# A change to a kernel

A Trainium2 kernel in raw Bass. Each change is traced through the code before it is run; then its result is given, and at the end why.

## The inputs

From the reference program:

~~~python
kernel_name = 'mk_xattn_ffn_d1_seqx_r2_d386d2'
~~~

The reference program's inputs, by name, type and shape:

~~~text
x: float32 [1, 4096, 512]
ctx_2048: float32 [1, 3202, 1024]
mask_BxS2_if0: int32 [1, 3202]
L0_xattn_W_in: float32 [512, 512]
L0_xattn_b_in: float32 [512]
L0_xattn_g_res: float32 [512]
L0_xattn_g_init: float32 [1024]
L0_ffn_w1: float32 [512, 2048]
L0_ffn_b1: float32 [2048]
L0_ffn_w2: float32 [2048, 512]
L0_ffn_b2: float32 [512]
~~~

## The kernel

This version passes the check below. Parts that the changes do not touch are left out, as marked.

~~~python
import math
from contextlib import ExitStack
import concourse.bass as bass
from concourse import mybir
ALU = mybir.AluOpType
ACT = mybir.ActivationFunctionType
F32 = mybir.dt.float32
F32R = mybir.dt.float32r
BF16 = mybir.dt.bfloat16
I32 = mybir.dt.int32
U32 = mybir.dt.uint32
P = 128
S, D, HID = 4096, 512, 2048
CTX, DG = 3202, 1024
TI = 4
GR = P * TI
NG = S // GR
NT = S // P
K = D // P
M = HID // P
XR = 16
SR = 4
R = 4
BLK = P * R
HIST = 16
HP = HIST // R
NB = 7
NA = 2
STEP = BLK - HIST
# ... lines 30 to 32 left out
STORED = 16
MJ = 26
WCH = 8
WC = 2048
# ... lines 37 to 41 left out
B_COEF = math.exp(-0.001)
CREDIT = 2
ONE = 1
def wait_apart(engine, sem, value):
    engine.wait_ge(sem, value)
    engine.nop(nofuse=True)
class Tally:
# ... lines 49 to 54 left out
    def looped(self, i, first, per):
        self.entered, self.per = self.n, per
        self.base = (i - first) * per
# ... lines 58 to 61 left out
def xattn_ffn(nc, x, ctx, mask, w_in, b_in, g_res, g_init, w1, b1, w2, b2, out):
# ... lines 63 to 70 left out
    table = nc.dram_tensor("scan_table", [NB * STEP, D], F32, kind="Internal").ap()
    es = ExitStack()
    with es:
        def sb(name, shape, dt=F32):
            return es.enter_context(nc.sbuf_tensor(name, shape, dt))
# ... lines 76 to 78 left out
        KB = 1024
        SLAB = HEAD + (16 + 8 + 8 + 8 + 2 + 8 + 8 + 8 + 4) * KB
        slab = sb("slab", [P, SLAB // 4])
# ... lines 82 to 94 left out
        xt_hi = place("xt_hi", [P, K, GR], F32R, 8 * KB)
        xt_lo = place("xt_lo", [P, K, GR], F32R, 8 * KB)
        win_hi = place("win_hi", [P, K, D], F32R, offset=w_lo_at + 6 * WC * 4)
        win_lo = place("win_lo", [P, K, D], F32R, offset=w_lo_at + 7 * WC * 4)
# ... lines 99 to 107 left out
        cl = place("cl", [P, R, D], F32, 8 * KB)
# ... lines 109 to 112 left out
        oh_p = place("oh_p", [P, MJ, P], BF16, offset=w_hi_at + 5 * WC * 4)
        win_raw = place("win_raw", [P, K, D], F32, offset=w_hi_at + 4 * WC * 4)
        early_at = [x_next_at]
        def early(name, shape, dt=F32):
            t = place(name, shape, dt, offset=early_at[0])
            n = 2 if dt == BF16 else 4
            for v in shape[1:]:
                n *= v
            early_at[0] += -(-n // 32) * 32
            assert early_at[0] <= x_next_at + 8 * KB
            return t
        oh_q = early("oh_q", [P, MJ, NT], BF16)
        ch_all = place("ch_all", [P, R, D], F32, offset=x_cur_at)
        cl_next = place("cl_next", [P, R, D], F32, offset=w_lo_at + 5 * WC * 4)
        ch_next = place("ch_next", [P, R, D], F32, offset=w_hi_at)
        def xa(t):
            return (xa_odd if t // 8 % 2 else xa_even)[:, t % 8, :]
        b_in_b = sb("b_in_b", [P, D])
        b2_b = sb("b2_b", [P, D])
        g_init_b = sb("g_init_b", [P, D])
        ident = sb("ident", [P, P])
        tri = early("tri", [P, P])
# ... lines 135 to 141 stand in the diff
        st_a = sb("st_a", [P, 2, 6])
        mv_a = sb("mv_a", [P, XR, 2])
        va_a = sb("va_a", [P, 2])
        ra = sb("ra", [P, XR])
        mr_a = sb("mr_a", [P, 2])
        na_bias = sb("na_bias", [P, XR])
        st_b = sb("st_b", [P, TI, 6])
        mv_b = sb("mv_b", [P, TI, 2])
        va_b = sb("va_b", [P, TI])
        rb = sb("rb", [P, TI])
        ss_h = sb("ss_h", [P, R])
        ss_l = sb("ss_l", [P, R])
        ss_h_next = sb("ss_h_next", [P, R])
# ... lines 155 to 160 stand in the diff
        cum_f = early("cum_f", [P, 3, MJ])
        one_row = early("one_row", [P, MJ])
        cum_i = early("cum_i", [P, 3, MJ], I32)
        ia = early("ia", [P, MJ], I32)
        ib = early("ib", [P, MJ], I32)
# ... lines 166 to 173 stand in the diff
        plug_f = early("plug_f", [P, NG, TI])
        plug = sb("plug", [P, NT], I32)
        idx = sb("idx", [P, TI], I32)
        def bank(name):
            return es.enter_context(nc.psum_tensor(name, [P, 512], F32))
        t_bank = [bank(f"t_bank{i}") for i in range(2)]
        h_bank = [bank(f"h_bank{i}") for i in range(2)]
        acc = [bank(f"acc{i}") for i in range(TI)]
        first_bank = [t_bank[0], t_bank[1], acc[2]]
        p_bank = [acc[0], acc[1], h_bank[1]]
# ... lines 184 to 188 left out
        x1_stored = [sem(f"x1_stored{i}") for i in range(SR)]
# ... lines 190 to 196 left out
        table_stored = sem("table_stored")
# ... lines 198 to 204 left out
        onehots = sem("onehots")
# ... lines 206 to 229 left out
        rc_ready = sem("rc_ready")
        scaled = sem("scaled")
# ... lines 232 to 248 left out
        def _(sp):
            sp.dma_start(xa(0), x_v[0, :, 0, :]).then_inc(xa_loaded[0], 16)
            for i in range(2):
                c = slice(i * D // 2, (i + 1) * D // 2)
                sp.dma_start(win_raw[:, :, c], win_v[:, :, c]).then_inc(win_loaded[i], 16)
            wait_apart(sp, mask_cleared, 1)
            full = CTX // MJ
            sp.dma_start(mask_i[0:full, :], mask_v[0:full * MJ].rearrange("(p j) -> p j", j=MJ)).then_inc(mask_loaded, 16)
            sp.dma_start(mask_i[full:full + 1, 0:CTX - full * MJ],
                         mask_v[full * MJ:CTX].rearrange("(p j) -> p j", p=1)).then_inc(mask_loaded, 16)
            def load_tile(t):
                sp.dma_start(xa(t), x_v[t // TI, :, t % TI, :]).then_inc(xa_loaded[t % XR], 16)
            def load_first_rows(dst, cols, loaded):
                p = ZEROS // R
                n = R - ZEROS % R
                sp.dma_start(dst[p:p + 1, R - n:R, :], ctx_v[0:n, cols].rearrange("(p j) d -> p j d", p=1))\
                    .then_inc(loaded, 16)
                sp.dma_start(dst[p + 1:P, :, :], ctx_v[n:BLK - ZEROS, cols].rearrange("(p j) d -> p j d", j=R))\
                    .then_inc(loaded, 16)
            def block_rows(b):
                return ctx_v[bass.ds(block_start(b), BLK), :].rearrange("(p j) d -> p j d", j=R)
            def load_low_half(b):
                sp.dma_start(cl[:], block_rows(b)[:, :, 0:D]).then_inc(cl_loaded, 16)
            def load_high_half(b, j):
                wait_apart(sp, sq_done, R * b + j - 1)
                sp.dma_start(ch[:, j % 2, :], block_rows(b)[:, j, D:DG]).then_inc(ch_loaded[j % 2], 16)
            def store_block(b, src):
                wait_apart(sp, block_ready, b + 1)
                sp.dma_start(table[bass.ds(STEP * b, STEP), :].rearrange("(p j) d -> p j d", j=R),
                             src[HP:P, :, :]).then_inc(table_stored, 16)
            def load_w1(q):
                c = slice(q * D, (q + 1) * D)
                sp.dma_start(w_raw[:, 0:K, c], w1_v[:, :, c]).then_inc(w1_loaded[q], 16)
            def load_w2(c):
# ... lines 283 to 288 stand in the diff
                wait_apart(sp, x1_stored[t % SR], 16 * (t // SR + 1))
            sp.sem_inc(table_stored, STORED)
            for t in range(1, 8):
                load_tile(t)
            wait_apart(sp, zeroed, 2)
            load_first_rows(ch_all, slice(D, DG), ch_all_loaded)
            load_tile(8)
            load_first_rows(cl, slice(0, D), cl_loaded)
            load_tile(9)
            sp.dma_start(ch_next[:], block_rows(1)[:, :, D:DG]).then_inc(ch_next_loaded, 16)
            sp.dma_start(cl_next[:], block_rows(1)[:, :, 0:D]).then_inc(cl_next_loaded, 16)
            for t in range(NT):
                if t > 0:
                    store_x1(t - 1)
                if t + 10 < NT:
# ... lines 304 to 333 stand in the diff
            def group(g, scan, more, prep):
                if scan:
                    b = NA + g
                    load_high_half(b, 2)
                    load_high_half(b, 3)
                if prep:
                    wait_apart(sp, x_cur_ready, g + 1)
                    sp.dma_start(x_next[:], x1_dram[g + 1, :, :, :]).then_inc(x_next_loaded, 16)
                if scan:
                    store_block(b, cl)
                if more:
                    wait_apart(sp, table_stored, STORED + 16 * (NA + g + 1))
                    load_high_half(NA + g + 1, 0)
                    load_high_half(NA + g + 1, 1)
                    load_low_half(NA + g + 1)
                for i in range(TI):
                    wait_apart(sp, acc_read, NT + TI * g + i + 1)
                    sp.dma_start(out_v[g, :, i, :], x_cur[:, i, :]).then_inc(out_stored, 16)
            with sp.Fori(0, NB - NA - 1) as g:
                group(g, True, True, True)
            group(NB - NA - 1, True, False, True)
            with sp.Fori(NB - NA, NG - 1) as g:
                group(g, False, False, True)
            group(NG - 1, False, False, False)
            wait_apart(sp, out_stored, 16 * TI * NG)
            wait_apart(sp, table_stored, STORED + 16 * NB)
        @block.gpsimd
        def _(pool):
            own = Tally(pool_self)
            def step(ins):
                wait_apart(pool, pool_self, own.inc(ins))
# ... lines 365 to 374 left out
            pool.iota(iota_p[:], [[1, P]], base=0, channel_multiplier=0,
                      allow_small_or_imprecise_dtypes=True).then_inc(consts_made, 1)
            pool.memset(neg_half[:], -0.5).then_inc(pool_self, 1)
            own.n += 1
            def band_part(q):
                step(pool.affine_select(out=band[:], in_=band[:], compare_op=ALU.not_equal, fill=A ** (R * q),
                                        base=q + 1, pattern=[[-1, P]], channel_multiplier=1))
            def scales(t0, n):
                u = slice(t0 % XR, t0 % XR + n)
                wait_apart(pool, mv_a_ready, t0 + n)
                step(pool.tensor_scalar(va_a[:, 0:n], mv_a[:, u, 1], 1.0 + RMS_EPS, LN_EPS * RMS_EPS, ALU.mult, ALU.add))
                step(pool.tensor_tensor(ra[:, u], va_a[:, 0:n], neg_half[:, 0:n], ALU.pow))
                step(pool.tensor_tensor(mr_a[:, 0:n], mv_a[:, u, 0], ra[:, u], ALU.mult))
                pool.tensor_scalar(na_bias[:, u], mr_a[:, 0:n], -1.0, 1.0, ALU.mult, ALU.mult).then_inc(ra_ready, n)
            def low_w1(q, k, high_ready):
                pool.wait_ge(w_hi_done, high_ready)
                r = slice(q * D, (q + 1) * D)
                pool.tensor_tensor(w_lo[:, k, r], w_raw[:, k, r], w_hi[:, k, r].bitcast(F32),
                                   ALU.subtract).then_inc(w1_ready, 1)
            def low_w2(c, q, high_ready):
                pool.wait_ge(w_hi_done, high_ready)
# ... lines 396 to 407 stand in the diff
            def gather_indices(g):
                step(pool.tensor_copy(idx[:], plug[:, bass.ds(TI * g, TI)]))
            def add_bias(i):
                step(pool.tensor_tensor(x_next[:, i, :], x_next[:, i, :], b_in_b[:], ALU.add))
            def add_context(g, i, blocks):
                rows = table[0:STEP * blocks, :]
                pool.indirect_dma_start(x_next[:, i, :], None, rows, bass.IndirectOffsetOnAxis(
                    ap=idx[:, i:i + 1].bitcast(U32), axis=0), compute_op=ALU.add).then_inc(gathered[i], 16)
            def group_scale(g):
                wait_apart(pool, mv_b_ready, TI * (g + 1))
                step(pool.tensor_scalar(va_b[:], mv_b[:, :, 1], LN_EPS, 1.0, ALU.add, ALU.mult))
# ... lines 419 to 479 stand in the diff
                if prep:
                    gather_indices(g + 1)
                    pool.wait_ge(x_next_loaded, 16 * (g + 2))
                    for i in range(TI):
                        add_bias(i)
                if first:
                    for q in range(4):
                        low_w2(2, q, 6)
                if prep:
                    blocks = NA + g + 1 if scan else NB
                    wait_apart(pool, table_stored, STORED + 16 * blocks)
                    for i in range(TI):
                        add_context(g + 1, i, blocks)
                    group_scale(g + 1)
            for g in range(NB - NA):
                group(g, True, True)
            with pool.Fori(NB - NA, NG - 1) as g:
                own.looped(g, NB - NA, 1 + TI + 1)
                group(g, False, True)
            own.left(NG - 1 - (NB - NA))
            group(NG - 1, False, False)
        @block.scalar
        def _(act):
# ... lines 503 to 506 left out
            def load_w1(q):
                c = slice(q * D, (q + 1) * D)
                act.dma_start(w_raw[:, 0:K, c], w1_v[:, :, c]).then_inc(w1_loaded[q], 16)
# ... lines 510 to 512 left out
            def high_w1(q):
                c = slice(q * D, (q + 1) * D)
                act.wait_ge(w1_loaded[q], 16)
                act.activation(w_hi[:, 0:K, c], w_raw[:, 0:K, c], ACT.Copy).then_inc(w_hi_done, 1)
            def high_w2(c):
                act.wait_ge(w2_loaded[c], 16)
                act.activation(w_hi[:, 4 + c, :], w_raw[:, 4 + c, :], ACT.Copy).then_inc(w_hi_done, 1)
# ... lines 520 to 522 left out
            def tile_norm(t):
# ... lines 524 to 527 left out
                act.activation(n_rows[:, t % TI, :], xa(t), ACT.Identity, bias=na_bias[:, u:u + 1],
                               scale=ra[:, u:u + 1]).then_inc(n_ready, 1)
            def tile_high(t):
                act.wait_ge(t_done, t + 1)
                if t >= HB:
                    act.wait_ge(h_used, t - HB + 1)
                act.activation(h_hi[:, t % HB, :], first_bank[t % 3][:], ACT.Copy).then_inc(t_hi, 1)
            def squares(j, high, rows, sum_h, sum_l):
# ... lines 536 to 547 stand in the diff
                               ACT.Copy).then_inc(t_hi, 1)
            tile_norm(0)
            act.wait_ge(g_res_loaded, 16)
            for k in range(K):
                act.wait_ge(win_t, k + 1)
                act.activation(win_hi[:, k, :], acc[k][:], ACT.Copy, scale=g_res_c[:, k:k + 1]).then_inc(win_hi_done, 1)
            tile_high(0)
            tile_norm(1)
            for v, src in ((g_init_b, g_init[0:D]), (b_in_b, b_in), (b2_b, b2)):
                act.dma_start(v[:], src.rearrange("(a n) -> a n", a=1).to_broadcast([P, D])).then_inc(small_loaded, 16)
            act.dma_start(b1_c[:], b1.rearrange("(m p) -> p m", p=P),
                          allow_slow_non_contiguous=True).then_inc(small_loaded, 16)
            tile_high(1)
            tile_norm(2)
            for t in range(NT):
                if t + 2 < NT:
# ... lines 564 to 575 stand in the diff
                        act.wait_ge(cl_loaded, 32)
                    squares(t - 5, ch_all[:, t - 5, :], cl, ss_h, ss_l)
                if 9 <= t <= 12:
                    if t == 9:
# ... lines 580 to 597 stand in the diff
                    transposed_high(0, 0)
                    transposed_high(0, 1)
                if t == 31:
                    transposed_high(0, 2)
                    transposed_high(0, 3)
            act.wait_ge(small_loaded, 16 * 4)
            def group(g, scan, prep):
                first = isinstance(g, int) and g == 0
                for m in range(M):
                    act.wait_ge(ffn1_done, M * g + m + 1)
                    if prep and m == M - 1:
                        transposed_high(g + 1, 0)
                        transposed_high(g + 1, 1)
                    act.wait_ge(h_used, NT + M * g + m - HB + 1)
# ... lines 612 to 626 stand in the diff
                        if m == 7:
                            for j in range(SR):
                                act.wait_ge(x1_stored[j], 16 * NT // SR)
                            high_w2(2)
                        if m == 8:
                            high_w1(3)
                        if m == 10:
                            high_w2(3)
# ... lines 635 to 638 left out
            with act.Fori(1, NB - NA) as g:
                own.looped(g, 1, R)
                group(g, True, True)
            own.left(NB - NA - 1)
            with act.Fori(NB - NA, NG - 1) as g:
# ... lines 644 to 646 left out
        def _(pe):
            pe.wait_ge(consts_made, 4)
            for k in range(K):
                pe.wait_ge(win_loaded[k // 2], 16)
                for c in range(K):
                    ins = nc.tensor.transpose(acc[k][:, c * P:(c + 1) * P], win_raw[:, c, k * P:(k + 1) * P], ident[:])
                ins.then_inc(win_t, 1)
            def transpose_first(t):
                pe.wait_ge(n_ready, t + 1)
                if t >= 3:
                    pe.wait_ge(t_lo, t - 2)
                elif t == 2:
                    pe.wait_ge(win_lo_done, K)
                for k in range(K):
                    ins = nc.tensor.transpose(first_bank[t % 3][:, k * P:(k + 1) * P],
                                              n_rows[:, t % TI, k * P:(k + 1) * P], ident[:])
                ins.then_inc(t_done, 1)
            def split_product(dst, a_hi, a_lo, b_hi, b_lo, first, final):
                nc.tensor.matmul(dst, a_hi, b_hi, start=first, stop=False)
                nc.tensor.matmul(dst, a_hi, b_lo, start=False, stop=False)
                return nc.tensor.matmul(dst, a_lo, b_hi, start=False, stop=final)
            def project(t):
                pe.wait_ge(t_lo, t + 1)
                if t >= 3:
                    pe.wait_ge(acc_read, t - 2)
                for k in range(K):
                    c = slice(k * P, (k + 1) * P)
                    if t == 0:
                        pe.wait_ge(win_hi_done, k + 1)
                        pe.wait_ge(win_lo_done, k + 1)
                    ins = split_product(p_bank[t % 3][:], h_hi[:, t % HB, c], h_lo[:, t % HB, c],
                                        win_hi[:, k, :], win_lo[:, k, :], k == 0, k == K - 1)
                ins.then_inc(h_used, 1)
            def carry(b, rows, dst):
                pe.wait_ge(l3_ready, b + 1)
                nc.tensor.matmul(dst, band[:], rows[:, R - 1, :], start=True, stop=True).then_inc(carried, 1)
# ... lines 683 to 685 left out
            def count_positions():
                pe.wait_ge(onehots, 3)
                for j in range(MJ):
                    ins = nc.tensor.matmul(h_bank[0][:, 0:NT], oh_p[:, j, :], oh_q[:, j, :], start=(j == 0), stop=(j == MJ - 1))
                ins.then_inc(counted, 1)
            def count_before():
                pe.wait_ge(cnt_ready, 1)
                nc.tensor.matmul(h_bank[0][:, 64:64 + NG], tri[:], row_tot[:], start=True, stop=True)
                nc.tensor.matmul(h_bank[0][:, 96:96 + NG], ones[:], row_tot[:], start=True, stop=True).then_inc(cnt_summed, 1)
            def transpose_second(g, i):
                pe.wait_ge(n_b_ready, TI * g + i + 1)
                pe.wait_ge(t_lo, NT + TI * g + i - 1)
                for k in range(K):
                    ins = nc.tensor.transpose(t_bank[i % 2][:, k * P:(k + 1) * P], n_rows[:, i, k * P:(k + 1) * P], ident[:])
# ... lines 700 to 708 stand in the diff
                    mask_totals()
# ... lines 710 to 720 stand in the diff
                    transpose_second(0, 1)
                if t == 31:
                    transpose_second(0, 2)
                    transpose_second(0, 3)
                project(t)
            pe.wait_ge(acc_read, NT - 2)
            pe.wait_ge(block_ready, NA)
            def ffn1(g, m):
# ... lines 729 to 734 left out
                if m == 0:
                    pe.wait_ge(t_hi, NT + TI * (g + 1))
                    pe.wait_ge(t_lo, NT + TI * (g + 1))
                for k in range(K):
                    c = slice(m * P, (m + 1) * P)
                    ins = split_product(h_bank[m % 2][:], w_hi[:, k, c], w_lo[:, k, c], xt_hi[:, k, :], xt_lo[:, k, :],
                                        k == 0, k == K - 1)
                ins.then_inc(ffn1_done, 1)
            def ffn2(g, m):
                pe.wait_ge(h_split, ONE + M * g + m + 1)
                if m == 0:
                    pe.wait_ge(acc_read, NT + TI * g)
# ... lines 747 to 751 left out
                for i in range(TI):
                    s = slice(i * P, (i + 1) * P)
                    ins = split_product(acc[i][:], h_hi[:, m % HB, s], h_lo[:, m % HB, s], w_hi[:, c, r], w_lo[:, c, r],
# ... lines 755 to 758 left out
            def group(g, scan, prep):
                for m in range(M):
# ... lines 761 to 766 left out
                    if scan and m == 6:
                        carry(NA + g, cl, t_bank[0][:])
# ... lines 769 to 773 left out
            with pe.Fori(0, NB - NA) as g:
                group(g, True, True)
            with pe.Fori(NB - NA, NG - 1) as g:
# ... lines 777 to 779 left out
        def _(dve):
            own = Tally(dve_self)
            def step(ins):
                dve.wait_ge(dve_self, own.inc(ins))
            dve.memset(mask_i[:], 0).then_inc(mask_cleared, 1)
            step(dve.memset(one_row[:], 1.0))
            dve.sem_inc(h_split, ONE)
            def tile_stats(t):
                dve.wait_ge(xa_loaded[t % XR], 16 * (t // XR) + 16)
                wait_apart(dve, dve_self, own.inc(dve.bn_stats(st_a[:, t % 2, :], xa(t))))
                dve.bn_aggr(mv_a[:, t % XR, :], st_a[:, t % 2, :]).then_inc(mv_a_ready, 1)
# ... lines 791 to 797 left out
            def scan_row(b, rows, j):
                if j == 1:
                    dve.wait_ge(scaled, R * b + R)
                ins = dve.scalar_tensor_tensor(rows[:, j, :], rows[:, j - 1, :], A, rows[:, j, :], ALU.mult, ALU.add)
                if j == R - 1:
                    ins.then_inc(l3_ready, 1)
                else:
                    step(ins)
            def add_carry(b, carry, rows, js):
                if 0 in js:
                    dve.wait_ge(carried, b + 1)
                for j in js:
                    ins = dve.scalar_tensor_tensor(rows[:, j, :], carry, A ** (j + 1), rows[:, j, :], ALU.mult, ALU.add)
                if R - 1 in js:
                    ins.then_inc(block_ready, 1)
            def bits(out_, in_, a, op0, b=None, op1=None):
                if op1 is None:
                    step(dve.tensor_scalar(out_, in_, a, None, op0))
                else:
                    step(dve.tensor_scalar(out_, in_, a, b, op0, op1))
            def mask_parts():
# ... lines 819 to 822 left out
                step(dve.tensor_copy(part_f[:], part_i[:]))
                for v in range(3):
                    step(dve.tensor_tensor_scan(cum_f[:, v, :], one_row[:], part_f[:, v, :], 0.0, ALU.mult, ALU.add))
                dve.tensor_copy(part_f[:, :, 0], cum_f[:, :, MJ - 1]).then_inc(tot_ready, 1)
            def mask_positions():
                dve.wait_ge(tot_summed, 1)
                step(dve.tensor_tensor(cum_f[:], cum_f[:], h_bank[0][:, 64:67].unsqueeze(2).to_broadcast([P, 3, MJ]), ALU.add))
                step(dve.tensor_copy(cum_i[:], cum_f[:]))
            def mask_carries():
                bits(ia[:], cum_i[:, 0, :], 11, ALU.logical_shift_right)
                step(dve.tensor_tensor(ib[:], cum_f[:, 1, :], ia[:], ALU.add))
                bits(ia[:], ib[:], 11, ALU.logical_shift_right)
                step(dve.tensor_tensor(ic[:], cum_f[:, 2, :], ia[:], ALU.add))
                bits(cum_i[:, 2, :], ic[:], 22, ALU.logical_shift_left)
                bits(cum_i[:, 1, :], ib[:], LOW, ALU.bitwise_and, 11, ALU.logical_shift_left)
                bits(cum_i[:, 0, :], cum_i[:, 0, :], LOW, ALU.bitwise_and)
                step(dve.tensor_tensor(ia[:], cum_i[:, 0, :], cum_i[:, 1, :], ALU.bitwise_or))
                step(dve.tensor_tensor(ia[:], ia[:], cum_i[:, 2, :], ALU.bitwise_or))
            def mask_places():
                step(dve.tensor_copy(fa[:], ia[:]))
                step(dve.tensor_scalar(fa[:], fa[:], -1.0, None, ALU.add))
                step(dve.tensor_scalar(fb[:], fa[:], 0.0, float(S), ALU.is_lt, ALU.mult))
# ... lines 845 to 851 stand in the diff
                bits(ic[:], ia[:], TI - 1, ALU.bitwise_and)
                step(dve.tensor_tensor(ib[:], ib[:], ic[:], ALU.bitwise_or))
                step(dve.tensor_copy(pos_q[:], ib[:]))
# ... lines 855 to 864 stand in the diff
                    dve.wait_ge(win_hi_done, k + 1)
                    dve.scalar_tensor_tensor(win_lo[:, k, :], acc[k][:], g_res_c[:, k:k + 1], win_hi[:, k, :].bitcast(F32),
                                             ALU.mult, ALU.subtract).then_inc(win_lo_done, 1)
            def count_rows():
                dve.wait_ge(counted, 1)
                step(dve.tensor_scalar(cnt[:].rearrange("p g i -> p (g i)"), h_bank[0][:, 0:NT], 1.0, None, ALU.min))
                for i in range(1, TI):
                    step(dve.tensor_tensor(cnt[:, :, i], cnt[:, :, i], cnt[:, :, i - 1], ALU.add))
                dve.tensor_copy(row_tot[:], cnt[:, :, TI - 1]).then_inc(cnt_ready, 1)
            def finish_plug():
                dve.wait_ge(cnt_summed, 1)
                step(dve.tensor_copy(grp[:], h_bank[0][:, 96:96 + NG]))
                step(dve.tensor_tensor_scan(fa[:, 0:NG], one_row[:, 0:NG], grp[:], -1.0, ALU.mult, ALU.add))
                step(dve.tensor_tensor(fa[:, 0:NG], fa[:, 0:NG], grp[:], ALU.subtract))
                step(dve.tensor_tensor(fa[:, 0:NG], fa[:, 0:NG], h_bank[0][:, 64:64 + NG], ALU.add))
                step(dve.tensor_tensor(plug_f[:], cnt[:], fa[:, 0:NG].unsqueeze(2).to_broadcast([P, NG, TI]), ALU.add))
                dve.tensor_scalar(plug[:], plug_f[:].rearrange("p g i -> p (g i)"), 0.0, float(OFF), ALU.max, ALU.add).then_inc(plug_ready, 1)
# ... lines 882 to 886 left out
            def second_norm(g, i):
                dve.wait_ge(mv_b_ready, TI * (g + 1))
                dve.wait_ge(rb_ready, g + 1)
                if isinstance(g, int) and g == 0:
                    dve.wait_ge(t_done, NT - TI + i + 1)
                else:
                    dve.wait_ge(t_done, NT + TI * g)
                dve.tensor_scalar(n_rows[:, i, :], x_next[:, i, :], mv_b[:, i, 0:1], rb[:, i:i + 1],
                                  ALU.subtract, ALU.mult).then_inc(n_b_ready, 1)
            def transposed_low(g, i):
                dve.wait_ge(t_hi, NT + TI * g + i + 1)
                dve.tensor_tensor(xt_lo[:, :, i * P:(i + 1) * P], t_bank[i % 2][:].rearrange("p (k r) -> p k r", k=K),
                                  xt_hi[:, :, i * P:(i + 1) * P].bitcast(F32), ALU.subtract).then_inc(t_lo, 1)
# ... lines 900 to 908 stand in the diff
            tile_stats(5)
            for t in range(NT):
                if t > 0:
# ... lines 912 to 918 stand in the diff
                if t == 5:
                    mask_carries()
                if t == 6:
                    mask_places()
                if t == 7:
                    mask_rows()
                if t == 8:
                    one_hots_q()
                if t == 9:
# ... lines 928 to 953 stand in the diff
                if t == 29:
                    for i in range(TI):
                        second_norm(0, i)
                if t == 30:
                    transposed_low(0, 0)
                    transposed_low(0, 1)
                if t == 31:
                    transposed_low(0, 2)
                    transposed_low(0, 3)
            tile_add(NT - 1)
            def group(g, scan, prep):
                first = isinstance(g, int) and g == 0
                for m in range(M):
# ... lines 967 to 970 left out
                    dve.wait_ge(h_used, NT + M * g + m - HB + 1)
                    dve.tensor_tensor(h_lo[:, m % HB, :], g_f32[:], h_hi[:, m % HB, :].bitcast(F32),
                                      ALU.subtract).then_inc(h_split, 1)
                    if scan and m == 5:
                        for j in range(1, R):
                            scan_row(NA + g, cl, j)
                    if scan and m == 7:
                        add_carry(NA + g, t_bank[0][:], cl, range(R))
                    if first and m == 10:
                        dve.wait_ge(w_hi_done, 7)
                        for k in range(K):
# ... lines 982 to 984 left out
                    if first and m == 11:
# ... lines 986 to 1000 left out
                for i in range(TI):
                    if i < TI - 1:
                        dve.wait_ge(acc_done, (TI - 1) * g + i + 1)
                    else:
                        dve.wait_ge(h_used, NT + M * (g + 1))
                    dve.tensor_tensor(x_cur[:, i, :], acc[i][:], x_cur[:, i, :], ALU.add).then_inc(acc_read, 1)
            group(0, True, True)
            with dve.Fori(1, NB - NA) as g:
                own.looped(g, 1, R - 2 + TI)
                group(g, True, True)
            own.left(NB - NA - 1)
            with dve.Fori(NB - NA, NG - 1) as g:
                own.looped(g, NB - NA, TI)
                group(g, False, True)
            own.left(NG - 1 - (NB - NA))
# ... lines 1016 to 1019 left out
def kernel(**inputs):
# ... lines 1021 to 1030 left out
    for i, (shape, dtype) in enumerate(_OUTS):
        dt = _mybir.dt.from_np(_np.dtype(dtype))
        args.append(nc.dram_tensor(f"out_{i}_dram", shape, dt, kind="ExternalOutput").ap())
# ... lines 1034 to 1036 left out
~~~

## The check

Each version is built for the chip and then run in the instruction-level simulator with its race detector on. The run must end, and the outputs must be finite and agree with the reference within bounds. A version can fail by a data race, a semaphore race, a deadlock, NaN or inf, wrong values, a read of memory that it has not written, or a refusal by the build. The simulator fills memory that was never written with NaN and refuses most reads of bytes that still belong to an earlier tile.

## Change 1, to the kernel above

~~~diff
--- before.py
+++ after.py
@@ -135,7 +135,6 @@
         ones = early("ones", [P, P])
         band = sb("band", [P, P])
         iota_p = early("iota_p", [P, P])
-        iota_b = early("iota_b", [P, P], BF16)
         b1_c = sb("b1_c", [P, M])
         g_res_c = sb("g_res_c", [P, K])
         neg_half = sb("neg_half", [P, TI])
@@ -155,6 +154,7 @@
         ss_l_next = sb("ss_l_next", [P, R])
         ss = sb("ss", [P, R])
         rc = sb("rc", [P, R])
+        rc_next = sb("rc_next", [P, R])
         mask_i = early("mask_i", [P, MJ], I32)
         part_i = early("part_i", [P, 3, MJ], I32)
         part_f = early("part_f", [P, 3, MJ])
@@ -166,8 +166,8 @@
         ic = early("ic", [P, MJ], I32)
         fa = early("fa", [P, MJ])
         fb = early("fb", [P, MJ])
-        pos_p = early("pos_p", [P, MJ], BF16)
-        pos_q = early("pos_q", [P, MJ], BF16)
+        pos_p = early("pos_p", [P, MJ])
+        pos_q = early("pos_q", [P, MJ])
         cnt = early("cnt", [P, NG, TI])
         row_tot = early("row_tot", [P, NG])
         grp = early("grp", [P, NG])
@@ -283,6 +283,8 @@
                 sp.dma_start(w_raw[:, 4 + c, :].rearrange("p (m n) -> p m n", m=4), w2_v[c, :, :, :])\
                     .then_inc(w2_loaded[c], 16)
             def store_x1(t):
+                if t >= SR:
+                    wait_apart(sp, x1_stored[t % SR], 16 * (t // SR))
                 wait_apart(sp, acc_read, t + 1)
                 sp.dma_start(x1_dram[t // TI, :, t % TI, :], xa(t)).then_inc(x1_stored[t % SR], 16)
             def wait_x1(t):
@@ -304,30 +306,30 @@
                     if t + 10 >= XR:
                         wait_x1(t + 10 - XR)
                     load_tile(t + 10)
-                if t == 16:
-                    store_block(0, cl)
-                if t == 18:
+                if t == 17:
                     wait_apart(sp, plug_ready, 1)
                     for j in range(TI):
                         wait_x1(j)
                     sp.dma_start(x_next[:], x1_dram[0, :, :, :]).then_inc(x_next_loaded, 16)
-                if t == 20:
+                if t == 18:
+                    store_block(0, cl)
+                if t == 22:
                     wait_apart(sp, table_stored, STORED + 16)
+                    store_block(1, cl_next)
+                if t == 23:
                     load_low_half(NA)
-                if t == 21:
-                    store_block(1, cl_next)
-                if t == 22:
+                if t == 24:
                     load_high_half(NA, 0)
                     load_high_half(NA, 1)
                 if t == 26:
+                    load_w1(1)
+                if t == 29:
                     wait_apart(sp, table_stored, STORED + 16 * 2)
                     load_w2(1)
-                if t == 28:
-                    load_w1(2)
-                if t == 30:
-                    load_w1(3)
             store_x1(NT - 1)
+            load_w1(2)
             load_w2(2)
+            load_w1(3)
             load_w2(3)
             for t in range(NT - SR, NT):
                 wait_x1(t)
@@ -396,12 +398,12 @@
                 r = slice(q * D, (q + 1) * D)
                 pool.tensor_tensor(w_lo[:, 4 + c, r], w_raw[:, 4 + c, r], w_hi[:, 4 + c, r].bitcast(F32),
                                    ALU.subtract).then_inc(w2_ready, 1)
-            def context_scale(b, sum_h, sum_l):
+            def context_scale(b, sum_h, sum_l, out_):
                 pool.wait_ge(sq_done, R * b + R)
                 step(pool.tensor_tensor(ss[:], sum_h[:], sum_l[:], ALU.add))
                 step(pool.tensor_scalar(ss[:], ss[:], 1.0 / DG, RMS_EPS, ALU.mult, ALU.add))
-                step(pool.tensor_tensor(rc[:], ss[:], neg_half[:], ALU.pow))
-                pool.tensor_scalar(rc[:], rc[:], B_COEF, 1.0, ALU.mult, ALU.mult).then_inc(rc_ready, 1)
+                step(pool.tensor_tensor(ss[:], ss[:], neg_half[:], ALU.pow))
+                pool.tensor_scalar(out_[:], ss[:], B_COEF, 1.0, ALU.mult, ALU.mult).then_inc(rc_ready, 1)
             def times_g_init(b, j, rows):
                 pool.wait_ge(sq_done, R * b + j + 1)
                 pool.tensor_tensor(rows[:, j, :], rows[:, j, :], g_init_b[:], ALU.mult).then_inc(g_scaled, 1)
@@ -419,61 +421,57 @@
                 pool.tensor_tensor(rb[:], va_b[:], neg_half[:], ALU.pow).then_inc(rb_ready, 1)
             pool.memset(cl[:], 0.0).then_inc(zeroed, 1)
             pool.memset(ch_all[:], 0.0).then_inc(zeroed, 1)
-            scales(0, 1)
-            scales(1, 1)
-            scales(2, 2)
+            for t in range(4):
+                scales(t, 1)
             for q in range(HP):
                 band_part(q)
             pool.sem_inc(consts_made, 1)
             scales(4, 2)
             for t in range(NT):
-                if t % 2 == 0 and t + 6 < NT:
-                    scales(t + 6, 2)
                 if t == 5:
                     pool.wait_ge(small_loaded, 16 * 4)
                 if 5 <= t <= 8:
                     times_g_init(0, t - 5, cl)
                 if t == 8:
-                    context_scale(0, ss_h, ss_l)
+                    context_scale(0, ss_h, ss_l, rc)
                 if 9 <= t <= 12:
                     times_g_init(1, t - 9, cl_next)
                 if t == 12:
-                    context_scale(1, ss_h_next, ss_l_next)
-                if t in (13, 14):
-                    for k in (0, 1):
-                        low_w1(0, 2 * (t - 13) + k, 1)
-                if t in (16, 17):
-                    for q in (0, 1):
-                        low_w2(0, 2 * (t - 16) + q, 2)
-                if t == 19:
+                    context_scale(1, ss_h_next, ss_l_next, rc_next)
+                if t == 18:
                     pool.wait_ge(plug_ready, 1)
                     gather_indices(0)
                     pool.wait_ge(x_next_loaded, 16)
-                if t in (20, 21):
-                    add_bias(2 * (t - 20))
-                    add_bias(2 * (t - 20) + 1)
-                if t == 23:
-                    wait_apart(pool, table_stored, STORED + 16 * 2)
-                    for i in range(TI):
-                        add_context(0, i, 2)
-                if t in (26, 27):
-                    for k in (0, 1):
-                        low_w1(1, 2 * (t - 26) + k, 3)
+                if t in (19, 20):
+                    add_bias(2 * (t - 19))
+                    add_bias(2 * (t - 19) + 1)
+                if t % 2 == 0 and t + 6 < NT:
+                    scales(t + 6, 2)
+            wait_apart(pool, table_stored, STORED + 16 * 2)
+            for i in range(TI):
+                add_context(0, i, 2)
+            for k in range(K):
+                low_w1(0, k, 1)
             group_scale(0)
             for q in range(4):
-                low_w2(1, q, 4)
+                low_w2(0, q, 2)
             def group(g, scan, prep):
+                first = isinstance(g, int) and g == 0
+                if first:
+                    for k in range(K):
+                        low_w1(1, k, 3)
+                    for q in range(4):
+                        low_w2(1, q, 4)
                 if scan:
                     for j in range(R):
                         times_g_init(NA + g, j, cl)
-                    context_scale(NA + g, ss_h, ss_l)
+                    context_scale(NA + g, ss_h, ss_l, rc)
                 pool.wait_ge(n_b_ready, TI * (g + 1))
                 if not isinstance(g, int) or g > 0:
                     pool.wait_ge(out_stored, 16 * TI * g)
                 for i in range(TI):
                     ins = pool.tensor_tensor(x_cur[:, i, :], x_next[:, i, :], b2_b[:], ALU.add)
                 ins.then_inc(x_cur_ready, 1)
-                first = isinstance(g, int) and g == 0
                 if first:
                     for k in range(K):
                         low_w1(2, k, 5)
@@ -536,12 +534,12 @@
                 v = own.inc(act.activation(high, high, ACT.Square, accum_out=sum_h[:, j:j + 1]))
                 act.wait_ge(act_self, v)
                 act.activation(high, rows[:, j, :], ACT.Square, accum_out=sum_l[:, j:j + 1]).then_inc(sq_done, 1)
-            def scale_rows(b, rows, js):
+            def scale_rows(b, rows, by, js):
                 if 0 in js:
                     act.wait_ge(rc_ready, b + 1)
                 for j in js:
                     act.wait_ge(g_scaled, R * b + j + 1)
-                    act.activation(rows[:, j, :], rows[:, j, :], ACT.Copy, scale=rc[:, j:j + 1]).then_inc(scaled, 1)
+                    act.activation(rows[:, j, :], rows[:, j, :], ACT.Copy, scale=by[:, j:j + 1]).then_inc(scaled, 1)
             def transposed_high(g, i):
                 act.wait_ge(t_done, NT + TI * g + i + 1)
                 act.activation(xt_hi[:, :, i * P:(i + 1) * P], t_bank[i % 2][:].rearrange("p (k r) -> p k r", k=K),
@@ -564,12 +562,10 @@
                     tile_high(t + 2)
                 if t + 3 < NT:
                     tile_norm(t + 3)
-                if t == 8:
+                if t == 16:
                     load_w1(0)
-                if t == 11:
+                if t == 19:
                     load_w2(0)
-                if t == 15:
-                    load_w1(1)
                 if 5 <= t <= 8:
                     if t == 5:
                         act.wait_ge(ch_all_loaded, 32)
@@ -580,18 +576,14 @@
                         act.wait_ge(ch_next_loaded, 16)
                         act.wait_ge(cl_next_loaded, 16)
                     squares(t - 9, ch_next[:, t - 9, :], cl_next, ss_h_next, ss_l_next)
-                if t in (10, 11):
-                    scale_rows(0, cl, (2 * (t - 10), 2 * (t - 10) + 1))
-                if t == 13:
+                if t in (11, 12):
+                    scale_rows(0, cl, rc, (2 * (t - 11), 2 * (t - 11) + 1))
+                if t in (15, 16):
+                    scale_rows(1, cl_next, rc_next, (2 * (t - 15), 2 * (t - 15) + 1))
+                if t == 23:
                     high_w1(0)
-                if t in (14, 15):
-                    scale_rows(1, cl_next, (2 * (t - 14), 2 * (t - 14) + 1))
-                if t == 16:
+                if t == 26:
                     high_w2(0)
-                if t == 20:
-                    high_w1(1)
-                if t == 29:
-                    high_w2(1)
                 if t == 30:
                     for j in range(SR):
                         act.wait_ge(x1_stored[j], 16 * 24 // SR)
@@ -612,15 +604,19 @@
                     act.activation(h_hi[:, m % HB, :], h_bank[m % 2][:], ACT.Gelu, bias=b1_c[:, m:m + 1])
                     act.wait_ge(h_split, ONE + M * g + m)
                     act.activation(g_f32[:], h_bank[m % 2][:], ACT.Gelu, bias=b1_c[:, m:m + 1]).then_inc(gelu_done, 1)
-                    if scan and m <= 2:
+                    if first and m == 0:
+                        high_w1(1)
+                    if first and m == 1:
+                        high_w2(1)
+                    if scan and first <= m <= 2 + first:
                         b = NA + g
-                        for j in ((0, 1), (2,), (3,))[m]:
+                        for j in ((0, 1), (2,), (3,))[m - first]:
                             act.wait_ge(ch_loaded[j % 2], 16 * (2 * g + j // 2 + 1))
                             if j == 0:
                                 act.wait_ge(cl_loaded, 16 * (b + 1))
                             squares(j, ch[:, j % 2, :], cl, ss_h, ss_l)
                     if scan and m == 4:
-                        scale_rows(NA + g, cl, range(R))
+                        scale_rows(NA + g, cl, rc, range(R))
                     if first:
                         if m == 5:
                             high_w1(2)
@@ -700,9 +696,10 @@
                 ins.then_inc(t_done, 1)
             transpose_first(0)
             transpose_first(1)
-            project(0)
-            transpose_first(2)
-            for t in range(1, NT):
+            for t in range(3):
+                project(t)
+                transpose_first(t + 2)
+            for t in range(3, NT):
                 if t + 2 < NT:
                     transpose_first(t + 2)
                 if t == 3:
@@ -710,11 +707,11 @@
                 if t == 12:
                     count_positions()
                 if t == 14:
+                    count_before()
+                if t == 15:
                     pe.wait_ge(consts_made, 5)
                     carry(0, cl, acc[3][:])
-                if t == 15:
-                    count_before()
-                if t == 18:
+                if t == 20:
                     carry(1, cl_next, acc[3][:])
                 if t == 30:
                     transpose_second(0, 0)
@@ -845,7 +842,6 @@
                 step(dve.tensor_tensor(fa[:], fa[:], fb[:], ALU.add))
                 step(dve.tensor_scalar(ia[:], fa[:], -1.0, float(S), ALU.max, ALU.min))
             def mask_rows():
-                step(dve.tensor_copy(iota_b[:], iota_p[:]))
                 bits(ib[:], ia[:], 2, ALU.arith_shift_right, P - 1, ALU.bitwise_and)
                 step(dve.tensor_copy(pos_p[:], ib[:]))
                 bits(ib[:], ia[:], 9, ALU.arith_shift_right, 2, ALU.logical_shift_left)
@@ -855,10 +851,10 @@
             def one_hots_p(j0, j1):
                 n = j1 - j0
                 dve.tensor_tensor(oh_p[:, j0:j1, :], pos_p[:, j0:j1].unsqueeze(2).to_broadcast([P, n, P]),
-                                  iota_b[:].unsqueeze(1).to_broadcast([P, n, P]), ALU.is_equal).then_inc(onehots, 1)
+                                  iota_p[:].unsqueeze(1).to_broadcast([P, n, P]), ALU.is_equal).then_inc(onehots, 1)
             def one_hots_q():
                 dve.tensor_tensor(oh_q[:], pos_q[:].unsqueeze(2).to_broadcast([P, MJ, NT]),
-                                  iota_b[:, 0:NT].unsqueeze(1).to_broadcast([P, MJ, NT]), ALU.is_equal).then_inc(onehots, 1)
+                                  iota_p[:, 0:NT].unsqueeze(1).to_broadcast([P, MJ, NT]), ALU.is_equal).then_inc(onehots, 1)
             def low_w_in(ks):
                 dve.wait_ge(g_res_loaded, 16)
                 for k in ks:
@@ -900,9 +896,9 @@
             tile_stats(0)
             tile_stats(1)
             low_w_in((0, 1))
+            tile_stats(2)
             tile_low(0)
             low_w_in((2, 3))
-            tile_stats(2)
             tile_stats(3)
             tile_low(1)
             tile_stats(4)
@@ -912,7 +908,7 @@
                     tile_add(t - 1)
                 if t + 2 < NT:
                     tile_low(t + 2)
-                if t == 1:
+                if t == 2:
                     mask_parts()
                 if t == 4:
                     mask_positions()
@@ -928,26 +924,32 @@
                     one_hots_p(0, MJ // 2)
                 if t == 10:
                     one_hots_p(MJ // 2, MJ)
-                if t == 12:
+                if t == 13:
                     scan_row(0, cl, 1)
                     scan_row(0, cl, 2)
-                if t == 13:
+                    count_rows()
+                if t == 14:
                     scan_row(0, cl, 3)
-                    count_rows()
                 if t == 15:
-                    add_carry(0, acc[3][:], cl, range(R))
+                    finish_plug()
                 if t == 16:
+                    add_carry(0, acc[3][:], cl, (0, 1))
+                if t == 17:
+                    add_carry(0, acc[3][:], cl, (2, 3))
+                if t == 18:
                     scan_row(1, cl_next, 1)
                     scan_row(1, cl_next, 2)
-                    finish_plug()
-                if t == 17:
+                if t == 19:
                     scan_row(1, cl_next, 3)
-                if t == 19:
-                    add_carry(1, acc[3][:], cl_next, (0, 1))
-                if t == 20:
-                    add_carry(1, acc[3][:], cl_next, (2, 3))
-                if t + 6 < NT:
+                if t == 21:
+                    add_carry(1, acc[3][:], cl_next, range(R))
+                if t < 23:
                     tile_stats(t + 6)
+                if t == 23:
+                    tile_stats(29)
+                    tile_stats(30)
+                if t == 24:
+                    tile_stats(31)
                 if t == 28:
                     for i in range(TI):
                         second_stats(0, i)
~~~

### Trace

1. The diff in order.
   - Allocation: `iota_b` goes, `rc_next` is new, `pos_p` and `pos_q` become F32.
   - SP: `store_x1` gains a wait on `x1_stored`. The `x_next` load moves to t=17, `store_block(0)` to 18, `store_block(1)` to 22, the `cl` reload to 23, `ch` to 24, w1(1) to 26, w2(1) to 29. w1(2) and w1(3) follow the loop.
   - Pool: `context_scale` takes an output and works in `ss`. `scales` comes at the end of an iteration. Low weight parts move past the loop and into group 0.
   - ACT: `scale_rows` takes `by`. Weight loads and high parts are later, and the group-0 squares are at m=1..3.
   - PE: projection and transposition swap for t=1 and 2. `count_before` is at 14, carries at 15 and 20.
   - DVE: `tile_stats`, mask, scan, carry and plug work move. The one-hots read `iota_p`.

2. Space in the `early` area of 8192 bytes: `oh_q` 1664, `tri`, `ones` and `iota_p` 1536, `mask_i` 128, `part_i` and `part_f` 640, `cum_f` 320, `one_row` 128, `cum_i` 320, `ia`, `ib`, `ic` 384, `fa` and `fb` 256, `pos_p` and `pos_q` 256, `cnt` 128, `row_tot` and `grp` 64, `plug_f` 128. The total is 5952, so the assert holds. `rc_next` needs 16 bytes per partition outside the slab. That growth is small.

3. One-hots: `pos_p` [P,26] F32 is compared with `iota_p` F32 into the bf16 `oh_p`. Both inputs are SBUF over all partitions, as VectorE may read. Values 0..127 are exact. `iota_p` is written by Pool's `iota`, and the removed copy itself read it at DVE t=7, before the one-hots, with no wait on Pool removed beside it. `pos_q` is written through a `step` before use.

4. Does the `x_next` load at SP t=17 overwrite live early data? SP waits `plug_ready` 1, which comes from the last instruction of `finish_plug`. That instruction follows `cnt_summed` (PE finished with `tri`, `ones`), and `counted` before it (PE finished with `oh_q`). DVE's readers of `iota_p` and `one_row` precede it in the FIFO, and it is itself the reader of `plug_f`. The four `wait_x1(j)` cover the DRAM source. The load is safe.

5. PE start. The order is project(0), transpose 2, project(1), transpose 3, project(2), transpose 4, then t=3 with transpose 5 and `mask_totals`. project(0) needs `t_lo` 1 and `win_lo_done` 4. DVE gives them from `tile_low(0)` and `low_w_in((2, 3))`, neither of which needs transpose 2. project(1) needs `t_lo` 2, produced before the DVE loop. project(2) needs `t_lo` 3, from DVE t=0, which needs only transpose 2. `mask_parts` at DVE t=2 needs transpose 4, issued before PE's t=3. No transpose is lost: 2, 3, 4 come from the short loop, 5 to 31 from the long one.

6. Statistics and Pool scales. DVE covers tiles 0 to 5 before the loop, 6 to 28 at t=0..22, 29 and 30 at 23, 31 at 24. Pool covers 0,1,2,3, then (4,5), then (6,7) at t=0 up to (30,31) at t=24. Can the late position starve ACT? At Pool t=8, `context_scale(0)` waits `sq_done` 4 from ACT t=8, whose `tile_norm(11)` needs the scales of Pool t=4. At Pool t=12 the wait is `sq_done` 8 from ACT t=12, whose `tile_norm(15)` needs Pool t=8. At Pool t=18 the wait on `x_next_loaded` needs `acc_read` 17 from DVE t=17, thus `tile_norm(19)`, scaled at Pool t=12. No cycle.

7. `rc` and `rc_next`. Pool writes `ss`, waits by `step`, and writes the output with `rc_ready`. ACT reads `rc` for block 0 at t=11,12 and `rc_next` for block 1 at t=15,16 after `rc_ready` 2. Block 2 writes `rc` after `sq_done` 12, which ACT raises after its block-0 reads. For `ss_h`, ACT's squares of block 2 follow its `rc_ready` wait, so Pool has read the old sums. Reuse of `ss` lies behind intervening Pool waits, and each Q7 core keeps its own partitions.

8. Scan of block 0: `scaled` 4 from ACT t=12 feeds rows 1, 2 at DVE t=13. Row 3 at t=14 gives `l3_ready` 1, and PE t=15 carries into `acc[3]`. DVE reads it at t=16 for rows 0,1 and t=17 for 2,3, with `block_ready` on row 3. Does carry(1) write `acc[3]` under these reads? PE t=20 waits `l3_ready` 2, from DVE t=19, after both. DVE t=21 waits `carried` 2. Its `tile_low(23)` needs PE t=21, already past the carry. `p_bank` is acc0, acc1, h_bank1, so the bank is otherwise free.

9. Counting in `h_bank[0]`: PE t=12 counts once `onehots` is 3 (DVE t=8,9,10). DVE t=13 reads after `counted`. PE t=14 waits `cnt_ready`, and DVE t=15 waits `cnt_summed`. PE reaches 14 before DVE's t=15 `tile_low(17)` is needed. No bank overlap and no cycle.

10. Stores and reloads. SP t=18 stores `cl` after `block_ready` 1. SP t=22 waits `STORED + 16` = 32 before storing block 1, and t=23 reloads `cl` after that same wait. w2(1) goes to `w_raw[:, 5, :]`. Should `w_raw` share `w_lo`'s bytes, that is `cl_next`, and the wait for 48 stands directly before the load. w2(2) and w2(3) could meet `win_hi` and `win_lo`. `store_x1(NT - 1)` has waited `acc_read` 32, after all projections. In `store_x1`, t=4 waits 16 and t=31 waits 112 for tile 27: reachable, previously issued.

11. Weights. ACT's `w_hi_done` sequence is w1(0)=1, w2(0)=2, w1(1)=3, w2(1)=4, then w1(2)=5, w2(2)=6, w1(3)=7, w2(3)=8. Pool's `low_` waits are 1, 2, 3, 4, 5, 6, matching by chunk. `high_w1(0)` at ACT t=23 covers part of `ch_next`, last used by ACT at t=12. `high_w2(0)` covers `win_raw`, whose PE reads preceded `win_t` 4. `high_w2(1)` covers `oh_p`, read before the first `ffn1_done`.

12. Group 0 cycle test. Pool waits `w_hi_done` 3 and 4 before `times_g_init`. ACT supplies them at m=0 and m=1, needing only `ffn1` on quarter 0, whose low parts Pool finished before the group. Squares at m=1,2,3 give the j tuples (0,1),(2),(3) through `m - first`. `scale_rows` at m=4 waits `rc_ready` 3, which Pool gives after them. PE's m=4 needs quarter 1, available by then. Before that, `group_scale(0)` needs `mv_b_ready` 4 from DVE t=28, after the gathers Pool issues past `table_stored` 48 (SP t=22), and it is behind only w1(0) low, which ACT t=23 releases. In later groups `first` is False and the tuples keep m=0..2. The Tally's loop counts are unaffected.

13. Weighing. No fault follows from a printed line. The riskiest new access is the earlier overwrite of the `early` constants by the `x_next` load, closed by `wait_apart(sp, plug_ready, 1)` behind `cnt_summed`. Next is the reuse of `acc[3]`, closed by `l3_ready`. The placement of `w_raw` and `xa` is in left-out lines, yet the weight loads only move later, or keep their waits. The forecast is a pass.

Verdict before the run: it passes the check (chance of passing: 87 in 100).

### Result

The version passed the check. It also gave the right result on a Trainium2 chip.

## Why change 1 passed

A near version failed with a semaphore race:

~~~text
SemaphoreRace: Activation (I-1555) waits for semaphore $122 x1_stored1 >= 96, which can be met by SP (I-253) (incremented it to 96) and also by SP (I-277) (incremented it to 112): on hardware the wait may pass after either.
~~~

From that version to this one:

~~~diff
--- before.py
+++ after.py
@@ -284,4 +284,6 @@
                     .then_inc(w2_loaded[c], 16)
             def store_x1(t):
+                if t >= SR:
+                    wait_apart(sp, x1_stored[t % SR], 16 * (t // SR))
                 wait_apart(sp, acc_read, t + 1)
                 sp.dma_start(x1_dram[t // TI, :, t % TI, :], xa(t)).then_inc(x1_stored[t % SR], 16)
~~~

The weakest place is the count of `x1_stored`. ACT at t=30 waits for `16 * 24 // SR` = 96 on each of the four semaphores. On `x1_stored[1]` the stores of tiles 1, 5, 9, 13, 17 and 21 bring it to 96, and tile 25 brings it to 112. SP's own `wait_x1(t + 10 - XR)` stops at tile 15 (t=21), and `acc_read` orders a store after DVE's work but here not the store of tile 25 after that of tile 21. So without the new wait, tiles 21 and 25 can be in flight together.

The near version shows this: the message names 96 from one SP instruction and 112 from another for the same ACT wait. These are likely the stores of tiles 21 and 25. The added `wait_apart(sp, x1_stored[t % SR], 16 * (t // SR))` holds tile 25 until the count is 96 (25 // 4 = 6), so nothing from tile 25 can help to meet 96.

The deciding rule comes from the message. The Trainium skill's DMA page supports it: two DMAs in flight on one semaphore can fill each other's count, and completion is not FIFO per issuing engine. The kernel before the change passed without these lines. The chip run of this version gave the right result; the near version on a chip: not run.

The trace in hindsight. The forecast was right. Step 10 touches the deciding line but only tests whether it can be met ("reachable, previously issued"). It never sets it against ACT's wait for 96 at t=30, so the real risk was left open. One detail in step 6 is false: "`acc_read` 17 from DVE t=17, thus `tile_norm(19)`". `tile_add` of tile 16 stands before `tile_low(19)`, and PE transposes only up to tile 18 before `project(16)`, so `tile_norm(18)` is enough. Both tiles are scaled at Pool t=12, so the conclusion stands. Step 10's placement of `w_raw` rested on left-out lines. The pass raised no fault over that placement or over the `acc[3]` reuse of step 8.

To carry over. When several DMA stores share a semaphore in rotation and another engine waits for an intermediate count, check that a later store cannot help to meet that count, for example because each later store is issued only after the earlier count is complete or after that wait has passed. Testing that the wait can be met is not enough.
